# A change to a kernel

A Trainium2 kernel in raw Bass. Each change is traced through the code before it is run; then its result is given, and at the end why.

## The kernel

This version passes the check below.

~~~python
import concourse.bass as bass
from concourse import mybir
from contextlib import ExitStack
P = 128
def rectangles(n):
    room = -(-n * (n - 1) // 2 // P) * P
    for rows in range(n, 0, -1):
        found, j1, at = [], n, 0
        while j1 > 1:
            for r in range(min(rows, j1 - 1), 0, -1):
                rest = (j1 - r) * (j1 - r - 1) // 2
                left, step = j1 - r - 1, max(r - 1, 1)
                least = (left // step) * step * (step - 1) // 2
                if at + r * (j1 - 1) + rest + least <= room:
                    break
            found.append((j1 - r, j1, at))
            at += r * (j1 - 1)
            j1 -= r
        if at <= room:
            return found, room
    raise ValueError(n)
def chunk_rows(n_rows):
    return max(r for r in range(1, P + 1) if n_rows % r == 0)
def dlrm_tower(nc, cold_ids, hot_ids, dense, cold, hot, w_dense, w_pairs, b1, w2, b2, w3, out):
    fp32, fp32r, int32 = mybir.dt.float32, mybir.dt.float32r, mybir.dt.int32
    ACT, ALU = mybir.ActivationFunctionType, mybir.AluOpType
    B, D = dense.shape
    HOT = len(hot)
    NC = 1 + len(cold)
    N = NC + HOT
    H1, H2 = w2.shape[1] * P, w2.shape[2]
    M1, M2 = H1 // P, H2 // P
    SIDES = 2
    SB = SIDES * P
    STEPS = B // SB
    RECTANGLES, PLACES = rectangles(N)
    C = PLACES // P
    S = 32
    Q = 4
    GROUPS = [range(q, min(q + Q, NC)) for q in range(0, NC, Q)]
    NG = len(GROUPS)
    GATHERED = [len([slot for slot in group if slot]) for group in GROUPS]
    R = chunk_rows(hot[0].shape[0])
    CH = [t.shape[0] // R for t in hot]
    assert all(t.shape[0] % R == 0 for t in hot)
    PER_LOT = 512 // SB
    LOTS = [range(h, min(h + PER_LOT, HOT)) for h in range(0, HOT, PER_LOT)]
    NL = len(LOTS)
    OH = 2
    NT = 2
    VISITS = [("cold", side, q) for side in range(SIDES) for q in range(NG)] + [("hot", 0, lot) for lot in range(NL)]
    BANK = [n % NT for n in range(len(VISITS))]
    PER_STEP = [BANK.count(k) for k in range(NT)]
    PROLOGUE = [BANK[SIDES * NG:].count(k) for k in range(NT)]
    def visit(i, what, side, q):
        n = VISITS.index((what, side, q))
        k = BANK[n]
        return k, i * PER_STEP[k] + (PROLOGUE[k] + BANK[:n].count(k))
    def cold_filled(i, side, q):
        n = VISITS.index(("cold", side, q))
        k = BANK[n]
        return k, i * BANK[:SIDES * NG].count(k) + BANK[:n + 1].count(k)
    ctx = ExitStack()
    with ctx:
        def sb(name, shape, dt=fp32):
            return ctx.enter_context(nc.sbuf_tensor(name, shape, dt))
        def pb(name, shape):
            return ctx.enter_context(nc.psum_tensor(name, shape, fp32))
        def sem(name):
            return ctx.enter_context(nc.semaphore(name))
        idx = sb("idx", [P, STEPS * SIDES, NC - 1], int32)
        rows = [sb(f"rows{s}", [P, NC, D]) for s in range(SIDES)]
        featT = [sb(f"featT{s}", [P, P * N + S]) for s in range(SIDES)]
        pairs = [sb(f"pairs{s}", [P, PLACES]) for s in range(SIDES)]
        denseT = sb("denseT", [P, SB])
        ident = sb("ident", [P, P])
        sizes = sorted(set(CH))
        row_no_int = sb("row_no_int", [P, sum(sizes)], int32)
        row_no = sb("row_no", [P, sum(sizes)])
        ids_wide = sb("ids_wide", [P, HOT, SB], int32)
        onehot = [sb(f"onehot{o}", [P, max(CH[o::OH]), SB], fp32r) for o in range(OH)]
        table = [[sb(f"table{h}_{x}", [P, CH[h], D], fp32r) for x in ("high", "low")] for h in range(HOT)]
        wd = sb("wd", [P, H1])
        wp = sb("wp", [P, C, H1])
        w2s = sb("w2s", [P, M1, H2])
        w3s = sb("w3s", [P, M2])
        b1s = sb("b1s", [P, M1])
        b2s = sb("b2s", [P, M2])
        RAW_PLACES = 3
        RAW = max(max(CH) * D, H1)
        sizes_of = {"hid1": M1 * SB, "hid2": M2 * SB, "pairsT": C * SB, "square": (N - 1) * S}
        arena = sb("arena", [P, max(RAW_PLACES * RAW, sum(sizes_of.values()))])
        raw = [arena[:, k * RAW:(k + 1) * RAW] for k in range(RAW_PLACES)]
        view, at = {}, 0
        for name, size in sizes_of.items():
            view[name] = arena[:, at:at + size]
            at += size
        hid1 = view["hid1"].rearrange("p (m b) -> p m b", b=SB)
        hid2 = view["hid2"].rearrange("p (m b) -> p m b", b=SB)
        pairsT = view["pairsT"].rearrange("p (c b) -> p c b", b=SB)
        square = view["square"].rearrange("p (j i) -> p j i", i=S)
        y_row = sb("y_row", [1, B])
        bankT = [pb(f"bankT{k}", [P, 512]) for k in range(NT)]
        gram = [pb(f"gram{s}", [P, S, S]) for s in range(SIDES)]
        bankH = [pb(f"bankH{k}", [P, 512]) for k in range(2)]
        idx_loaded = sem("idx_loaded")
        ids_wide_loaded = sem("ids_wide_loaded")
        dense_loaded = [sem(f"dense_loaded{s}") for s in range(SIDES)]
        rows_loaded = [[sem(f"rows_loaded{s}_{q}") for q in range(NG)] for s in range(SIDES)]
        small_loaded = sem("small_loaded")
        raw_loaded = [sem(f"raw_loaded{k}") for k in range(RAW_PLACES)]
        high_ready = sem("high_ready")
        split_ready = sem("split_ready")
        wd_ready = sem("wd_ready")
        ident_zero = sem("ident_zero")
        ident_ready = sem("ident_ready")
        row_no_counted = sem("row_no_counted")
        row_no_ready = sem("row_no_ready")
        slack_ready = sem("slack_ready")
        bankT_full = [sem(f"bankT_full{k}") for k in range(NT)]
        bankT_free = [sem(f"bankT_free{k}") for k in range(NT)]
        onehot_ready = sem("onehot_ready")
        onehot_used = sem("onehot_used")
        denseT_ready = sem("denseT_ready")
        gram_full = sem("gram_full")
        square_ready = sem("square_ready")
        pairs_ready = sem("pairs_ready")
        pairsT_full = sem("pairsT_full")
        pairsT_ready = sem("pairsT_ready")
        hid1_full = sem("hid1_full")
        hid1_ready = sem("hid1_ready")
        hid2_full = sem("hid2_full")
        hid2_ready = sem("hid2_ready")
        y_full = sem("y_full")
        y_taken = sem("y_taken")
        y_stored = sem("y_stored")
        SMALL = 6
        dense_t = dense.rearrange("(t p) d -> t p d", p=P)
        block = ctx.enter_context(nc.Block())
        def by_sample(side):
            return featT[side][:, 0:P * N].rearrange("p (b n) -> p b n", n=N)
        def row_no_of(h, c):
            k = sum(size for size in sizes if size < CH[h]) + c
            return row_no[0:R, k:k + 1]
        def hidden1_at(m):
            return bankH[m // 2][:, (m % 2) * SB:(m % 2 + 1) * SB]
        def hidden2_at(m):
            return bankH[0][:, m * SB:(m + 1) * SB]
        def wait(eng, semaphore, value):
            if not isinstance(value, int) or value > 0:
                eng.wait_ge(semaphore, value)
        @block.sync
        def _(sp):
            def load_raw(n):
                k = n % RAW_PLACES
                wait(sp, split_ready, n - RAW_PLACES + 1)
                sp.dma_start(raw[k][0:R, 0:CH[n] * D], hot[n].rearrange("(p c) d -> p (c d)", p=R))\
                  .then_inc(raw_loaded[k], 16)
            def load_dense(i, side):
                sp.dma_start(rows[side][:, 0, :], dense_t[i * SIDES + side, :, :]).then_inc(dense_loaded[side], 16)
            def load_ids_wide(i):
                sp.dma_start(ids_wide[:, :, :].rearrange("p h b -> p (h b)"), hot_ids[i:i + 1, :].partition_broadcast(P))\
                  .then_inc(ids_wide_loaded, 16)
            sp.dma_start(idx[:, :, :].rearrange("p t f -> p (t f)"), cold_ids).then_inc(idx_loaded, 16)
            load_raw(0)
            load_ids_wide(0)
            load_raw(1)
            load_raw(2)
            load_dense(0, 0)
            load_dense(0, 1)
            for n in range(RAW_PLACES, HOT):
                load_raw(n)
            sp.dma_start(wd[:, :], w_dense[:, 0, :]).then_inc(small_loaded, 16)
            wait(sp, split_ready, HOT - RAW_PLACES + 1)
            sp.dma_start(raw[HOT % RAW_PLACES][:, 0:H1], w_dense[:, 1, :]).then_inc(raw_loaded[HOT % RAW_PLACES], 16)
            for dst, src in ((wp[:, :, :], w_pairs), (w2s[:, :, :], w2), (w3s[:, :], w3), (b1s[:, :], b1), (b2s[:, :], b2)):
                sp.dma_start(dst, src).then_inc(small_loaded, 16)
            for i in range(1, STEPS):
                sp.wait_ge(onehot_ready, i * HOT)
                load_ids_wide(i)
                for side in range(SIDES):
                    k, count = cold_filled(i - 1, side, 0)
                    sp.wait_ge(bankT_full[k], count)
                    load_dense(i, side)
            sp.wait_ge(y_taken, STEPS)
            sp.dma_start(out.rearrange("b a -> a b"), y_row[:, :]).then_inc(y_stored, 16)
            sp.wait_ge(y_stored, 16)
        @block.gpsimd
        def _(pool):
            nc.gpsimd.memset(ident[:, :], 0.0).then_inc(ident_zero, 1)
            at = 0
            for size in sizes:
                nc.gpsimd.iota(row_no_int[:, at:at + size], [[1, size]], base=0, channel_multiplier=size)\
                  .then_inc(row_no_counted, 1)
                at += size
            pool.wait_ge(ident_zero, 1)
            nc.gpsimd.affine_select(out=ident[:, :], in_=ident[:, :], compare_op=ALU.not_equal, fill=1.0,
                                    base=0, pattern=[[-1, P]], channel_multiplier=1).then_inc(ident_ready, 1)
            pool.wait_ge(idx_loaded, 16)
            for i in range(STEPS):
                for side in range(SIDES):
                    for q, group in enumerate(GROUPS):
                        if i:
                            k, count = cold_filled(i - 1, side, q)
                            pool.wait_ge(bankT_full[k], count)
                        for slot in group:
                            if slot:
                                nc.gpsimd.indirect_dma_start(
                                    rows[side][:, slot, :], None, cold[slot - 1][:, :],
                                    bass.IndirectOffsetOnAxis(ap=idx[:, i * SIDES + side, slot - 1:slot], axis=0),
                                ).then_inc(rows_loaded[side][q], 16)
        @block.tensor
        def _(pe):
            def hot_lot(i, lot):
                k, before = visit(i, "hot", 0, lot)
                wait(pe, bankT_free[k], before)
                for h in LOTS[lot]:
                    if isinstance(i, int) and i == -1:
                        pe.wait_ge(split_ready, h + 1)
                    pe.wait_ge(onehot_ready, (i + 1) * HOT + (h + 1))
                    o = bankT[k][:, (h - LOTS[lot][0]) * SB:(h - LOTS[lot][0] + 1) * SB]
                    for c in range(CH[h]):
                        for x in range(2):
                            last = nc.tensor.matmul(o, table[h][x][0:R, c, :], onehot[h % OH][0:R, c, :],
                                                    start=c == x == 0, stop=c == CH[h] - 1 and x == 1)
                    last.then_inc(onehot_used, 1)
            def transpose_group(i, side, q):
                k, before = visit(i, "cold", side, q)
                pe.wait_ge(rows_loaded[side][q], i * (16 * GATHERED[q]) + 16 * GATHERED[q])
                if q == 0:
                    pe.wait_ge(dense_loaded[side], i * 16 + 16)
                wait(pe, bankT_free[k], before)
                for n, slot in enumerate(GROUPS[q]):
                    last = nc.tensor.transpose(bankT[k][:, n * P:(n + 1) * P], rows[side][:, slot, :], ident[:, :])
                last.then_inc(bankT_full[k], 1)
            def products(i, side):
                upto = VISITS.index(("cold", side, NG - 1))
                for k in range(NT):
                    pe.wait_ge(bankT_free[k], i * PER_STEP[k] + (PROLOGUE[k] + BANK[:upto + 1].count(k)))
                x = featT[side]
                for g in range(S):
                    for a in range(P // S):
                        at = (a * S + g) * N
                        last = nc.tensor.matmul(gram[side][a * S:(a + 1) * S, g, 0:N - 1], x[:, at:at + S],
                                                x[:, at + 1:at + N], start=True, stop=True)
                last.then_inc(gram_full, 1)
            def transpose_pairs(i, side):
                pe.wait_ge(pairs_ready, i * SIDES + (side + 1))
                if side == 1:
                    wait(pe, y_taken, i)
                for c in range(C):
                    last = nc.tensor.transpose(bankH[side][:, c * P:(c + 1) * P], pairs[side][:, c * P:(c + 1) * P],
                                               ident[:, :])
                last.then_inc(pairsT_full, 1)
            def layer1(i, m):
                if m == 0:
                    pe.wait_ge(pairsT_ready, i * SIDES + SIDES)
                    pe.wait_ge(denseT_ready, i * SIDES + SIDES)
                o, w = hidden1_at(m), slice(m * P, (m + 1) * P)
                nc.tensor.matmul(o, wd[:, w], denseT[:, :], start=True, stop=False)
                for c in range(C):
                    last = nc.tensor.matmul(o, wp[:, c, w], pairsT[:, c, :], start=False, stop=c == C - 1)
                if m % 2:
                    last.then_inc(hid1_full, 1)
            def layer2(i):
                for m in range(M2):
                    w = slice(m * P, (m + 1) * P)
                    for c in range(M1):
                        if m == 0 and c % 2 == 0:
                            pe.wait_ge(hid1_ready, i * 2 + (c // 2 + 1))
                        last = nc.tensor.matmul(hidden2_at(m), w2s[:, c, w], hid1[:, c, :],
                                                start=c == 0, stop=c == M1 - 1)
                last.then_inc(hid2_full, 1)
            def layer3(i):
                pe.wait_ge(hid2_ready, i + 1)
                for c in range(M2):
                    last = nc.tensor.matmul(bankH[1][0:1, 0:SB], w3s[:, c:c + 1], hid2[:, c, :],
                                            start=c == 0, stop=c == M2 - 1)
                last.then_inc(y_full, 1)
            def step(i, last=False):
                def hot(lot):
                    if lot < NL and not last:
                        hot_lot(i, lot)
                for side in range(SIDES):
                    for q in range(NG):
                        transpose_group(i, side, q)
                for side in range(SIDES):
                    products(i, side)
                hot(0)
                for side in range(SIDES):
                    transpose_pairs(i, side)
                hot(1)
                layer1(i, 0)
                layer1(i, 1)
                hot(2)
                layer1(i, 2)
                layer1(i, 3)
                hot(3)
                layer2(i)
                hot(4)
                layer3(i)
            for side in range(SIDES):
                pe.wait_ge(slack_ready, side + 1)
            pe.wait_ge(ident_ready, 1)
            for lot in range(NL):
                hot_lot(-1, lot)
            pe.wait_ge(small_loaded, SMALL * 16)
            pe.wait_ge(wd_ready, 1)
            step(0)
            with pe.Fori(1, STEPS - 1) as i:
                step(i)
            step(STEPS - 1, last=True)
        def copy_group(i, eng, copy, side, q):
            k, count = cold_filled(i, side, q)
            eng.wait_ge(bankT_full[k], count)
            group = GROUPS[q]
            src = bankT[k][:, 0:len(group) * P].rearrange("p (n b) -> p n b", b=P)
            if q == 0:
                copy(denseT[:, side * P:(side + 1) * P], bankT[k][:, 0:P]).then_inc(denseT_ready, 1)
            copy(by_sample(side)[:, :, group[0]:group[-1] + 1].rearrange("p b n -> p n b"), src).then_inc(bankT_free[k], 1)
        def on_scalar(side, q):
            return q % 2 == 0
        @block.scalar
        def _(act):
            def high(n):
                k = n % RAW_PLACES
                act.wait_ge(raw_loaded[k], (n // RAW_PLACES + 1) * 16)
                nc.scalar.copy(table[n][0][0:R, :, :].rearrange("p c d -> p (c d)"), raw[k][0:R, 0:CH[n] * D])\
                  .then_inc(high_ready, 1)
            def copy_hot(i, lot):
                k, _ = visit(i, "hot", 0, lot)
                act.wait_ge(onehot_used, (i + 1) * HOT + (LOTS[lot][-1] + 1))
                group, first = LOTS[lot], NC + LOTS[lot][0]
                src = bankT[k][:, 0:len(group) * SB].rearrange("p (n s b) -> p n s b", s=SIDES, b=P)
                for side in range(SIDES):
                    last = nc.scalar.copy(by_sample(side)[:, :, first:first + len(group)].rearrange("p b n -> p n b"),
                                          src[:, :, side, :])
                last.then_inc(bankT_free[k], 1)
            def copy_pairs(i, side):
                act.wait_ge(pairsT_full, i * SIDES + (side + 1))
                nc.scalar.copy(pairsT[:, :, side * P:(side + 1) * P],
                               bankH[side][:, 0:C * P].rearrange("p (c b) -> p c b", b=P)).then_inc(pairsT_ready, 1)
            def hidden1(i, half):
                act.wait_ge(hid1_full, i * 2 + (half + 1))
                for m in (2 * half, 2 * half + 1):
                    last = nc.scalar.activation(hid1[:, m, :], hidden1_at(m), ACT.Relu, bias=b1s[:, m:m + 1])
                last.then_inc(hid1_ready, 1)
            def hidden2(i):
                act.wait_ge(hid2_full, i + 1)
                for m in range(M2):
                    last = nc.scalar.activation(hid2[:, m, :], hidden2_at(m), ACT.Relu, bias=b2s[:, m:m + 1])
                last.then_inc(hid2_ready, 1)
            def result(i):
                act.wait_ge(y_full, i + 1)
                nc.scalar.copy(y_row[:, bass.ds(i * SB, SB)], bankH[1][0:1, 0:SB]).then_inc(y_taken, 1)
            def step(i, last=False):
                def hot(lot):
                    if lot < NL and not last:
                        copy_hot(i, lot)
                for side in range(SIDES):
                    for q in range(NG):
                        if on_scalar(side, q):
                            copy_group(i, act, nc.scalar.copy, side, q)
                hot(0)
                for side in range(SIDES):
                    copy_pairs(i, side)
                hot(1)
                hidden1(i, 0)
                hot(2)
                hidden1(i, 1)
                hot(3)
                hidden2(i)
                hot(4)
                result(i)
            copied = 0
            for h in range(HOT):
                high(h)
                if h >= 2 and h % PER_LOT == 1:
                    copy_hot(-1, copied)
                    copied += 1
            for lot in range(copied, NL):
                copy_hot(-1, lot)
            act.wait_ge(small_loaded, SMALL * 16)
            act.wait_ge(split_ready, HOT)
            act.wait_ge(wd_ready, 1)
            for i in range(STEPS):
                step(i, last=i == STEPS - 1)
        @block.vector
        def _(dve):
            def low(n):
                k = n % RAW_PLACES
                dve.wait_ge(high_ready, n + 1)
                nc.vector.tensor_tensor(table[n][1][0:R, :, :].rearrange("p c d -> p (c d)"), raw[k][0:R, 0:CH[n] * D],
                                        table[n][0][0:R, :, :].rearrange("p c d -> p (c d)").bitcast(fp32), ALU.subtract)\
                  .then_inc(split_ready, 1)
            def onehots(i, h):
                if h == 0:
                    dve.wait_ge(ids_wide_loaded, i * 16 + 16)
                wait(dve, onehot_used, i * HOT + (h - OH + 1))
                for c in range(CH[h]):
                    last = nc.vector.tensor_scalar(onehot[h % OH][0:R, c, :], ids_wide[0:R, h, :], row_no_of(h, c), None,
                                                   ALU.is_equal)
                last.then_inc(onehot_ready, 1)
            def triangle(i, side):
                dve.wait_ge(gram_full, i * SIDES + (side + 1))
                wait(dve, pairs_ready, i * SIDES + side)
                nc.vector.transpose(square[:, :, :], gram[side][:, :, 0:N - 1].rearrange("p g j -> p j g"))\
                  .then_inc(square_ready, 1)
                wait(dve, pairsT_full, (i - 1) * SIDES + (side + 1))
                dve.wait_ge(square_ready, i * SIDES + (side + 1))
                for j0, j1, at in RECTANGLES:
                    width = j1 - 1
                    last = nc.vector.tensor_copy(
                        pairs[side][:, at:at + (j1 - j0) * width].rearrange("p (j i) -> p j i", i=width),
                        square[:, j0 - 1:j1 - 1, 0:width])
                last.then_inc(pairs_ready, 1)
            for side in range(SIDES):
                nc.vector.memset(featT[side][:, P * N:P * N + S], 0.0).then_inc(slack_ready, 1)
            dve.wait_ge(row_no_counted, len(sizes))
            nc.vector.tensor_copy(row_no[:, :], row_no_int[:, :]).then_inc(row_no_ready, 1)
            dve.wait_ge(row_no_ready, 1)
            for h in range(HOT):
                onehots(0, h)
                low(h)
            dve.wait_ge(raw_loaded[HOT % RAW_PLACES], (HOT // RAW_PLACES + 1) * 16)
            dve.wait_ge(small_loaded, SMALL * 16)
            nc.vector.tensor_tensor(wd[:, :], wd[:, :], raw[HOT % RAW_PLACES][:, 0:H1], ALU.add).then_inc(wd_ready, 1)
            dve.wait_ge(wd_ready, 1)
            for i in range(STEPS):
                if i < STEPS - 1:
                    for h in range(OH):
                        onehots(i + 1, h)
                for side in range(SIDES):
                    for q in range(NG):
                        if not on_scalar(side, q):
                            copy_group(i, dve, nc.vector.tensor_copy, side, q)
                for side in range(SIDES):
                    triangle(i, side)
                if i < STEPS - 1:
                    for h in range(OH, HOT):
                        onehots(i + 1, h)
N_TABLES = 26
N_HOT = 10
def kernel(**inputs):
    import numpy as _np
    import concourse.bacc as _bacc
    from concourse import mybir as _mybir
    from concourse.bass_utils import run_bass_kernel_spmd as _run
    dense, ids = _np.asarray(inputs["r_dense_features"]), _np.asarray(inputs["ids"])
    tables = [_np.asarray(inputs[f"tbl_{f}"]) for f in range(N_TABLES)]
    w1, w2, w3 = (_np.asarray(inputs[n]) for n in ("W_top1", "W_top2", "W_top3"))
    b, d, n, h1, h2 = *dense.shape, N_TABLES + 1, w1.shape[1], w2.shape[1]
    by_size = sorted(range(N_TABLES), key=lambda f: len(tables[f]))
    hot, cold = by_size[:N_HOT], sorted(by_size[N_HOT:])
    feature = [0] + [1 + f for f in cold + hot]
    found, places = rectangles(n)
    w_pairs = _np.zeros((places, h1), w1.dtype)
    row = {}
    for i in range(n):
        for j in range(i + 1, n):
            row[i, j] = d + len(row)
    for j0, j1, at in found:
        for j in range(j0, j1):
            for i in range(j):
                pair = tuple(sorted((feature[i], feature[j])))
                w_pairs[at + (j - j0) * (j1 - 1) + i] = w1[row[pair]]
    w_pairs = w_pairs.reshape(-1, P, h1).transpose(1, 0, 2)
    w_dense = _np.stack([w1[0:d], w1[d + len(row):]], axis=1)
    step = 2 * P
    arrays = {
        "cold_ids": ids[:, cold].reshape(b // P, P, -1).transpose(1, 0, 2).reshape(P, -1),
        "hot_ids": ids[:, hot].reshape(b // step, step, -1).transpose(0, 2, 1).reshape(b // step, -1),
        "dense": dense,
        **{f"tbl_{f}": tables[f] for f in range(N_TABLES)},
        "w_dense": w_dense, "w_pairs": w_pairs,
        "b1": _np.asarray(inputs["b_top1"]).reshape(-1, P).T,
        "w2": w2.reshape(-1, P, h2).transpose(1, 0, 2),
        "b2": _np.asarray(inputs["b_top2"]).reshape(-1, P).T,
        "w3": w3.reshape(-1, P).T,
    }
    nc = _bacc.Bacc("TRN2", target_bir_lowering=False, num_devices=1)
    given = {k: _np.ascontiguousarray(a) for k, a in arrays.items()}
    ap = {k: nc.dram_tensor(f"in_{k}", a.shape, _mybir.dt.from_np(a.dtype), kind="ExternalInput").ap()
          for k, a in given.items()}
    out = nc.dram_tensor("out_y", (dense.shape[0], 1), _mybir.dt.float32, kind="ExternalOutput").ap()
    dlrm_tower(nc, ap["cold_ids"], ap["hot_ids"], ap["dense"], [ap[f"tbl_{f}"] for f in cold],
               [ap[f"tbl_{f}"] for f in hot], ap["w_dense"], ap["w_pairs"],
               ap["b1"], ap["w2"], ap["b2"], ap["w3"], out)
    r = _run(nc, [{f"in_{k}": a for k, a in given.items()}], core_ids=[0])
    return r.results[0]["out_y"]
~~~

## The check

Each version is built for the chip and then run in the instruction-level simulator with its race detector on. The run must end, and the outputs must be finite and agree with the reference within bounds. A version can fail by a data race, a semaphore race, a deadlock, NaN or inf, wrong values, a read of memory that it has not written, or a refusal by the build. The simulator fills memory that was never written with NaN and refuses most reads of bytes that still belong to an earlier tile. The race detector takes semaphore waits and drains, with what follows from them, as order. Queue order serves between TensorE's matmuls and transposes, except in the row-tile case below; on another engine it does not order a compute instruction's write after an earlier compute instruction's read, whatever the distance. It also counts as data races, when nothing orders them, two engines on one PSUM bank and 32-partition quadrant, reads included; two matmuls from different row tiles of one tiling mode into one bank and quadrant; and two Pool instructions in which different Q7 cores both read or both write the same 16 partitions, the cores being counted from each operand's start partition. A wait on an engine's compute instruction covers its earlier compute instructions. Most reads of SBUF or PSUM bytes last written under another tensor's name are refused, padding included.

## Change 1, to the kernel above

~~~diff
--- before.py
+++ after.py
@@ -43,23 +43,37 @@
     R = chunk_rows(hot[0].shape[0])
     CH = [t.shape[0] // R for t in hot]
     assert all(t.shape[0] % R == 0 for t in hot)
-    PER_LOT = 512 // SB
-    LOTS = [range(h, min(h + PER_LOT, HOT)) for h in range(0, HOT, PER_LOT)]
+    LOTS, h = [], 0
+    while h < HOT:
+        n = 2 if h + 1 < HOT and CH[h + 1] == CH[h] else 1
+        LOTS.append(range(h, h + n))
+        h += n
     NL = len(LOTS)
-    OH = 2
+    PIECES = []
+    for lot, tables in enumerate(LOTS):
+        ch = CH[tables[0]]
+        for chunks in (range(0, ch // 2), range(ch // 2, ch)) if len(tables) > 1 else (range(ch),):
+            PIECES.append((lot, chunks))
+    NP = len(PIECES)
+    LAST_PIECE = [max(n for n, (of, _) in enumerate(PIECES) if of == lot) for lot in range(NL)]
+    RING = 3
+    PIECE = max(len(chunks) * len(LOTS[lot]) for lot, chunks in PIECES) * SB
     NT = 2
-    VISITS = [("cold", side, q) for side in range(SIDES) for q in range(NG)] + [("hot", 0, lot) for lot in range(NL)]
+    VISITS = [("cold", 0, 0), ("hot", 0, 0), ("cold", 0, 1), ("hot", 0, 1), ("cold", 0, 2), ("hot", 0, 2),
+              ("cold", 0, 3), ("cold", 0, 4), ("cold", 1, 0), ("hot", 0, 3), ("cold", 1, 1), ("cold", 1, 2),
+              ("hot", 0, 4), ("cold", 1, 3), ("cold", 1, 4)]
+    assert len(VISITS) == SIDES * NG + NL
     BANK = [n % NT for n in range(len(VISITS))]
     PER_STEP = [BANK.count(k) for k in range(NT)]
-    PROLOGUE = [BANK[SIDES * NG:].count(k) for k in range(NT)]
+    COLD_PER_STEP = [sum(BANK[n] == k for n, v in enumerate(VISITS) if v[0] == "cold") for k in range(NT)]
     def visit(i, what, side, q):
         n = VISITS.index((what, side, q))
         k = BANK[n]
-        return k, i * PER_STEP[k] + (PROLOGUE[k] + BANK[:n].count(k))
+        return k, i * PER_STEP[k] + BANK[:n].count(k)
     def cold_filled(i, side, q):
         n = VISITS.index(("cold", side, q))
         k = BANK[n]
-        return k, i * BANK[:SIDES * NG].count(k) + BANK[:n + 1].count(k)
+        return k, i * COLD_PER_STEP[k] + sum(BANK[m] == k for m in range(n + 1) if VISITS[m][0] == "cold")
     ctx = ExitStack()
     with ctx:
         def sb(name, shape, dt=fp32):
@@ -78,7 +92,7 @@
         row_no_int = sb("row_no_int", [P, sum(sizes)], int32)
         row_no = sb("row_no", [P, sum(sizes)])
         ids_wide = sb("ids_wide", [P, HOT, SB], int32)
-        onehot = [sb(f"onehot{o}", [P, max(CH[o::OH]), SB], fp32r) for o in range(OH)]
+        onehot = [sb(f"onehot{o}", [P, PIECE], fp32r) for o in range(RING)]
         table = [[sb(f"table{h}_{x}", [P, CH[h], D], fp32r) for x in ("high", "low")] for h in range(HOT)]
         wd = sb("wd", [P, H1])
         wp = sb("wp", [P, C, H1])
@@ -86,7 +100,8 @@
         w3s = sb("w3s", [P, M2])
         b1s = sb("b1s", [P, M1])
         b2s = sb("b2s", [P, M2])
-        RAW_PLACES = 3
+        y_row = sb("y_row", [1, 2, SB])
+        RAW_PLACES = 5
         RAW = max(max(CH) * D, H1)
         sizes_of = {"hid1": M1 * SB, "hid2": M2 * SB, "pairsT": C * SB, "square": (N - 1) * S}
         arena = sb("arena", [P, max(RAW_PLACES * RAW, sum(sizes_of.values()))])
@@ -99,12 +114,11 @@
         hid2 = view["hid2"].rearrange("p (m b) -> p m b", b=SB)
         pairsT = view["pairsT"].rearrange("p (c b) -> p c b", b=SB)
         square = view["square"].rearrange("p (j i) -> p j i", i=S)
-        y_row = sb("y_row", [1, B])
         bankT = [pb(f"bankT{k}", [P, 512]) for k in range(NT)]
         gram = [pb(f"gram{s}", [P, S, S]) for s in range(SIDES)]
         bankH = [pb(f"bankH{k}", [P, 512]) for k in range(2)]
         idx_loaded = sem("idx_loaded")
-        ids_wide_loaded = sem("ids_wide_loaded")
+        ids_loaded = [sem(f"ids_loaded{lot}") for lot in range(NL)]
         dense_loaded = [sem(f"dense_loaded{s}") for s in range(SIDES)]
         rows_loaded = [[sem(f"rows_loaded{s}_{q}") for q in range(NG)] for s in range(SIDES)]
         small_loaded = sem("small_loaded")
@@ -157,16 +171,28 @@
                 sp.dma_start(raw[k][0:R, 0:CH[n] * D], hot[n].rearrange("(p c) d -> p (c d)", p=R))\
                   .then_inc(raw_loaded[k], 16)
             def load_dense(i, side):
+                if i:
+                    k, count = cold_filled(i - 1, side, 0)
+                    sp.wait_ge(bankT_full[k], count)
                 sp.dma_start(rows[side][:, 0, :], dense_t[i * SIDES + side, :, :]).then_inc(dense_loaded[side], 16)
-            def load_ids_wide(i):
-                sp.dma_start(ids_wide[:, :, :].rearrange("p h b -> p (h b)"), hot_ids[i:i + 1, :].partition_broadcast(P))\
-                  .then_inc(ids_wide_loaded, 16)
+            def load_ids(i, lot):
+                wait(sp, onehot_ready, (i - 1) * NP + LAST_PIECE[lot] + 1 if i else 0)
+                h0, h1 = LOTS[lot][0], LOTS[lot][-1] + 1
+                sp.dma_start(ids_wide[:, h0:h1, :].rearrange("p h b -> p (h b)"),
+                             hot_ids[i:i + 1, h0 * SB:h1 * SB].partition_broadcast(P)).then_inc(ids_loaded[lot], 16)
+            def store(i):
+                sp.wait_ge(y_taken, i + 1)
+                sp.dma_start(out[i * SB:(i + 1) * SB, :].rearrange("b a -> a b"), y_row[:, i % 2, :]).then_inc(y_stored, 16)
             sp.dma_start(idx[:, :, :].rearrange("p t f -> p (t f)"), cold_ids).then_inc(idx_loaded, 16)
+            load_ids(0, 0)
             load_raw(0)
-            load_ids_wide(0)
             load_raw(1)
+            load_dense(0, 0)
             load_raw(2)
-            load_dense(0, 0)
+            load_raw(3)
+            load_raw(4)
+            for lot in range(1, NL):
+                load_ids(0, lot)
             load_dense(0, 1)
             for n in range(RAW_PLACES, HOT):
                 load_raw(n)
@@ -176,15 +202,18 @@
             for dst, src in ((wp[:, :, :], w_pairs), (w2s[:, :, :], w2), (w3s[:, :], w3), (b1s[:, :], b1), (b2s[:, :], b2)):
                 sp.dma_start(dst, src).then_inc(small_loaded, 16)
             for i in range(1, STEPS):
-                sp.wait_ge(onehot_ready, i * HOT)
-                load_ids_wide(i)
-                for side in range(SIDES):
-                    k, count = cold_filled(i - 1, side, 0)
-                    sp.wait_ge(bankT_full[k], count)
-                    load_dense(i, side)
-            sp.wait_ge(y_taken, STEPS)
-            sp.dma_start(out.rearrange("b a -> a b"), y_row[:, :]).then_inc(y_stored, 16)
-            sp.wait_ge(y_stored, 16)
+                load_dense(i, 0)
+                load_ids(i, 0)
+                load_ids(i, 1)
+                load_ids(i, 2)
+                load_dense(i, 1)
+                load_ids(i, 3)
+                load_ids(i, 4)
+                if i > 1:
+                    store(i - 2)
+            store(STEPS - 2)
+            store(STEPS - 1)
+            sp.wait_ge(y_stored, STEPS * 16)
         @block.gpsimd
         def _(pool):
             nc.gpsimd.memset(ident[:, :], 0.0).then_inc(ident_zero, 1)
@@ -214,15 +243,22 @@
             def hot_lot(i, lot):
                 k, before = visit(i, "hot", 0, lot)
                 wait(pe, bankT_free[k], before)
-                for h in LOTS[lot]:
-                    if isinstance(i, int) and i == -1:
-                        pe.wait_ge(split_ready, h + 1)
-                    pe.wait_ge(onehot_ready, (i + 1) * HOT + (h + 1))
-                    o = bankT[k][:, (h - LOTS[lot][0]) * SB:(h - LOTS[lot][0] + 1) * SB]
-                    for c in range(CH[h]):
-                        for x in range(2):
-                            last = nc.tensor.matmul(o, table[h][x][0:R, c, :], onehot[h % OH][0:R, c, :],
-                                                    start=c == x == 0, stop=c == CH[h] - 1 and x == 1)
+                begun = False
+                for n, (of, chunks) in enumerate(PIECES):
+                    if of != lot:
+                        continue
+                    pe.wait_ge(onehot_ready, i * NP + (n + 1))
+                    for t, h in enumerate(LOTS[lot]):
+                        if isinstance(i, int) and i == 0:
+                            pe.wait_ge(split_ready, h + 1)
+                        o = bankT[k][:, t * SB:(t + 1) * SB]
+                        for m, c in enumerate(chunks):
+                            at = (m * len(LOTS[lot]) + t) * SB
+                            for x in range(2):
+                                last = nc.tensor.matmul(o, table[h][x][0:R, c, :], onehot[n % RING][0:R, at:at + SB],
+                                                        start=not begun, stop=c == CH[h] - 1 and x == 1,
+                                                        skip_group_check=True)
+                                begun = True
                     last.then_inc(onehot_used, 1)
             def transpose_group(i, side, q):
                 k, before = visit(i, "cold", side, q)
@@ -234,9 +270,11 @@
                     last = nc.tensor.transpose(bankT[k][:, n * P:(n + 1) * P], rows[side][:, slot, :], ident[:, :])
                 last.then_inc(bankT_full[k], 1)
             def products(i, side):
-                upto = VISITS.index(("cold", side, NG - 1))
+                upto = VISITS.index(("cold", 0, 4) if side == 0 else ("cold", 1, 4))
+                if side == 0:
+                    upto = VISITS.index(("hot", 0, NL - 1))
                 for k in range(NT):
-                    pe.wait_ge(bankT_free[k], i * PER_STEP[k] + (PROLOGUE[k] + BANK[:upto + 1].count(k)))
+                    pe.wait_ge(bankT_free[k], i * PER_STEP[k] + BANK[:upto + 1].count(k))
                 x = featT[side]
                 for g in range(S):
                     for a in range(P // S):
@@ -255,7 +293,7 @@
             def layer1(i, m):
                 if m == 0:
                     pe.wait_ge(pairsT_ready, i * SIDES + SIDES)
-                    pe.wait_ge(denseT_ready, i * SIDES + SIDES)
+                    pe.wait_ge(denseT_ready, i + 1)
                 o, w = hidden1_at(m), slice(m * P, (m + 1) * P)
                 nc.tensor.matmul(o, wd[:, w], denseT[:, :], start=True, stop=False)
                 for c in range(C):
@@ -277,49 +315,53 @@
                     last = nc.tensor.matmul(bankH[1][0:1, 0:SB], w3s[:, c:c + 1], hid2[:, c, :],
                                             start=c == 0, stop=c == M2 - 1)
                 last.then_inc(y_full, 1)
-            def step(i, last=False):
-                def hot(lot):
-                    if lot < NL and not last:
-                        hot_lot(i, lot)
-                for side in range(SIDES):
-                    for q in range(NG):
-                        transpose_group(i, side, q)
-                for side in range(SIDES):
-                    products(i, side)
-                hot(0)
-                for side in range(SIDES):
-                    transpose_pairs(i, side)
-                hot(1)
-                layer1(i, 0)
-                layer1(i, 1)
-                hot(2)
-                layer1(i, 2)
-                layer1(i, 3)
-                hot(3)
-                layer2(i)
-                hot(4)
-                layer3(i)
+            def step(i, first=False):
+                b = i - 1
+                transpose_group(i, 0, 0)
+                hot_lot(i, 0)
+                transpose_group(i, 0, 1)
+                hot_lot(i, 1)
+                transpose_group(i, 0, 2)
+                if not first:
+                    transpose_pairs(b, 0)
+                    transpose_pairs(b, 1)
+                hot_lot(i, 2)
+                transpose_group(i, 0, 3)
+                if not first:
+                    layer1(b, 0)
+                    layer1(b, 1)
+                transpose_group(i, 0, 4)
+                transpose_group(i, 1, 0)
+                hot_lot(i, 3)
+                transpose_group(i, 1, 1)
+                if not first:
+                    layer1(b, 2)
+                    layer1(b, 3)
+                transpose_group(i, 1, 2)
+                hot_lot(i, 4)
+                if not first:
+                    layer2(b)
+                transpose_group(i, 1, 3)
+                transpose_group(i, 1, 4)
+                products(i, 0)
+                if not first:
+                    layer3(b)
+                products(i, 1)
             for side in range(SIDES):
                 pe.wait_ge(slack_ready, side + 1)
             pe.wait_ge(ident_ready, 1)
-            for lot in range(NL):
-                hot_lot(-1, lot)
+            step(0, first=True)
             pe.wait_ge(small_loaded, SMALL * 16)
             pe.wait_ge(wd_ready, 1)
-            step(0)
-            with pe.Fori(1, STEPS - 1) as i:
+            with pe.Fori(1, STEPS) as i:
                 step(i)
-            step(STEPS - 1, last=True)
-        def copy_group(i, eng, copy, side, q):
-            k, count = cold_filled(i, side, q)
-            eng.wait_ge(bankT_full[k], count)
-            group = GROUPS[q]
-            src = bankT[k][:, 0:len(group) * P].rearrange("p (n b) -> p n b", b=P)
-            if q == 0:
-                copy(denseT[:, side * P:(side + 1) * P], bankT[k][:, 0:P]).then_inc(denseT_ready, 1)
-            copy(by_sample(side)[:, :, group[0]:group[-1] + 1].rearrange("p b n -> p n b"), src).then_inc(bankT_free[k], 1)
-        def on_scalar(side, q):
-            return q % 2 == 0
+            last = STEPS - 1
+            transpose_pairs(last, 0)
+            transpose_pairs(last, 1)
+            for m in range(M1):
+                layer1(last, m)
+            layer2(last)
+            layer3(last)
         @block.scalar
         def _(act):
             def high(n):
@@ -327,15 +369,27 @@
                 act.wait_ge(raw_loaded[k], (n // RAW_PLACES + 1) * 16)
                 nc.scalar.copy(table[n][0][0:R, :, :].rearrange("p c d -> p (c d)"), raw[k][0:R, 0:CH[n] * D])\
                   .then_inc(high_ready, 1)
+            def copy_cold(i, side, q):
+                k, count = cold_filled(i, side, q)
+                act.wait_ge(bankT_full[k], count)
+                group = GROUPS[q]
+                nc.scalar.copy(by_sample(side)[:, :, group[0]:group[-1] + 1].rearrange("p b n -> p n b"),
+                               bankT[k][:, 0:len(group) * P].rearrange("p (n b) -> p n b", b=P)).then_inc(bankT_free[k], 1)
             def copy_hot(i, lot):
                 k, _ = visit(i, "hot", 0, lot)
-                act.wait_ge(onehot_used, (i + 1) * HOT + (LOTS[lot][-1] + 1))
+                act.wait_ge(onehot_used, i * NP + LAST_PIECE[lot] + 1)
                 group, first = LOTS[lot], NC + LOTS[lot][0]
                 src = bankT[k][:, 0:len(group) * SB].rearrange("p (n s b) -> p n s b", s=SIDES, b=P)
                 for side in range(SIDES):
                     last = nc.scalar.copy(by_sample(side)[:, :, first:first + len(group)].rearrange("p b n -> p n b"),
                                           src[:, :, side, :])
                 last.then_inc(bankT_free[k], 1)
+            def copy_dense(i):
+                for side in range(SIDES):
+                    k, before = visit(i, "cold", side, 0)
+                    act.wait_ge(bankT_free[k], before + 1)
+                    last = nc.scalar.copy(denseT[:, side * P:(side + 1) * P], by_sample(side)[:, :, 0])
+                last.then_inc(denseT_ready, 1)
             def copy_pairs(i, side):
                 act.wait_ge(pairsT_full, i * SIDES + (side + 1))
                 nc.scalar.copy(pairsT[:, :, side * P:(side + 1) * P],
@@ -352,39 +406,69 @@
                 last.then_inc(hid2_ready, 1)
             def result(i):
                 act.wait_ge(y_full, i + 1)
-                nc.scalar.copy(y_row[:, bass.ds(i * SB, SB)], bankH[1][0:1, 0:SB]).then_inc(y_taken, 1)
-            def step(i, last=False):
-                def hot(lot):
-                    if lot < NL and not last:
-                        copy_hot(i, lot)
-                for side in range(SIDES):
-                    for q in range(NG):
-                        if on_scalar(side, q):
-                            copy_group(i, act, nc.scalar.copy, side, q)
-                hot(0)
-                for side in range(SIDES):
-                    copy_pairs(i, side)
-                hot(1)
-                hidden1(i, 0)
-                hot(2)
-                hidden1(i, 1)
-                hot(3)
-                hidden2(i)
-                hot(4)
-                result(i)
-            copied = 0
-            for h in range(HOT):
+                wait(act, y_stored, (i - 1) * 16)
+                nc.scalar.copy(y_row[:, i % 2, :], bankH[1][0:1, 0:SB]).then_inc(y_taken, 1)
+            def step(i):
+                b = i - 1
+                act.wait_ge(denseT_ready, i)
+                copy_cold(i, 0, 0)
+                copy_hot(i, 0)
+                copy_cold(i, 0, 1)
+                copy_hot(i, 1)
+                copy_cold(i, 0, 2)
+                copy_pairs(b, 0)
+                copy_pairs(b, 1)
+                copy_hot(i, 2)
+                copy_cold(i, 0, 3)
+                hidden1(b, 0)
+                copy_cold(i, 0, 4)
+                copy_cold(i, 1, 0)
+                copy_hot(i, 3)
+                copy_cold(i, 1, 1)
+                hidden1(b, 1)
+                copy_cold(i, 1, 2)
+                copy_hot(i, 4)
+                hidden2(b)
+                copy_cold(i, 1, 3)
+                copy_cold(i, 1, 4)
+                result(b)
+                copy_dense(i)
+            for h in (0, 1):
                 high(h)
-                if h >= 2 and h % PER_LOT == 1:
-                    copy_hot(-1, copied)
-                    copied += 1
-            for lot in range(copied, NL):
-                copy_hot(-1, lot)
+            copy_cold(0, 0, 0)
+            for h in (2, 3):
+                high(h)
+            copy_hot(0, 0)
+            copy_cold(0, 0, 1)
+            for h in (4, 5):
+                high(h)
+            copy_hot(0, 1)
+            copy_cold(0, 0, 2)
+            for h in range(6, HOT):
+                high(h)
+            copy_hot(0, 2)
+            copy_cold(0, 0, 3)
+            copy_cold(0, 0, 4)
+            copy_cold(0, 1, 0)
+            copy_hot(0, 3)
+            copy_cold(0, 1, 1)
+            copy_cold(0, 1, 2)
+            copy_hot(0, 4)
+            copy_cold(0, 1, 3)
+            copy_cold(0, 1, 4)
+            copy_dense(0)
             act.wait_ge(small_loaded, SMALL * 16)
             act.wait_ge(split_ready, HOT)
             act.wait_ge(wd_ready, 1)
-            for i in range(STEPS):
-                step(i, last=i == STEPS - 1)
+            for i in range(1, STEPS):
+                step(i)
+            last = STEPS - 1
+            copy_pairs(last, 0)
+            copy_pairs(last, 1)
+            hidden1(last, 0)
+            hidden1(last, 1)
+            hidden2(last)
+            result(last)
         @block.vector
         def _(dve):
             def low(n):
@@ -393,13 +477,20 @@
                 nc.vector.tensor_tensor(table[n][1][0:R, :, :].rearrange("p c d -> p (c d)"), raw[k][0:R, 0:CH[n] * D],
                                         table[n][0][0:R, :, :].rearrange("p c d -> p (c d)").bitcast(fp32), ALU.subtract)\
                   .then_inc(split_ready, 1)
-            def onehots(i, h):
-                if h == 0:
-                    dve.wait_ge(ids_wide_loaded, i * 16 + 16)
-                wait(dve, onehot_used, i * HOT + (h - OH + 1))
-                for c in range(CH[h]):
-                    last = nc.vector.tensor_scalar(onehot[h % OH][0:R, c, :], ids_wide[0:R, h, :], row_no_of(h, c), None,
-                                                   ALU.is_equal)
+            def piece(i, n):
+                lot, chunks = PIECES[n]
+                dve.wait_ge(ids_loaded[lot], i * 16 + 16)
+                same = [m for m in range(n) if m % RING == n % RING]
+                if same:
+                    dve.wait_ge(onehot_used, i * NP + same[-1] + 1)
+                elif i:
+                    dve.wait_ge(onehot_used, (i - 1) * NP + max(m for m in range(NP) if m % RING == n % RING) + 1)
+                h0, h1 = LOTS[lot][0], LOTS[lot][-1] + 1
+                width = (h1 - h0) * SB
+                for m, c in enumerate(chunks):
+                    last = nc.vector.tensor_scalar(onehot[n % RING][0:R, m * width:(m + 1) * width],
+                                                   ids_wide[0:R, h0:h1, :].rearrange("p h b -> p (h b)"),
+                                                   row_no_of(h0, c), None, ALU.is_equal)
                 last.then_inc(onehot_ready, 1)
             def triangle(i, side):
                 dve.wait_ge(gram_full, i * SIDES + (side + 1))
@@ -419,28 +510,28 @@
             dve.wait_ge(row_no_counted, len(sizes))
             nc.vector.tensor_copy(row_no[:, :], row_no_int[:, :]).then_inc(row_no_ready, 1)
             dve.wait_ge(row_no_ready, 1)
-            for h in range(HOT):
-                onehots(0, h)
-                low(h)
+            made = 0
+            for lot in range(NL):
+                for h in LOTS[lot]:
+                    low(h)
+                while made <= LAST_PIECE[lot]:
+                    piece(0, made)
+                    made += 1
             dve.wait_ge(raw_loaded[HOT % RAW_PLACES], (HOT // RAW_PLACES + 1) * 16)
             dve.wait_ge(small_loaded, SMALL * 16)
             nc.vector.tensor_tensor(wd[:, :], wd[:, :], raw[HOT % RAW_PLACES][:, 0:H1], ALU.add).then_inc(wd_ready, 1)
             dve.wait_ge(wd_ready, 1)
             for i in range(STEPS):
                 if i < STEPS - 1:
-                    for h in range(OH):
-                        onehots(i + 1, h)
-                for side in range(SIDES):
-                    for q in range(NG):
-                        if not on_scalar(side, q):
-                            copy_group(i, dve, nc.vector.tensor_copy, side, q)
+                    for n in range(RING):
+                        piece(i + 1, n)
                 for side in range(SIDES):
                     triangle(i, side)
                 if i < STEPS - 1:
-                    for h in range(OH, HOT):
-                        onehots(i + 1, h)
+                    for n in range(RING, NP):
+                        piece(i + 1, n)
 N_TABLES = 26
-N_HOT = 10
+N_HOT = 9
 def kernel(**inputs):
     import numpy as _np
     import concourse.bacc as _bacc
~~~

### Trace

1. Hunks in order.
- Lots: `LOTS` pairs tables of equal `CH`. New `PIECES`, `RING = 3`, `LAST_PIECE`. `VISITS` is one interleaved order of 15, with counts from `PER_STEP` and `COLD_PER_STEP`.
- SBUF: `onehot` is three flat slots, `y_row` becomes `[1, 2, SB]`, `RAW_PLACES` goes 3 to 5, and `ids_loaded` is one semaphore per lot.
- SP: per-lot id loads and a `store(i)` per step on `y_stored`.
- PE: `hot_lot` by pieces with one start per bank, `products` with new bounds, and `step` runs the MLP of step b = i-1.
- ACT: takes all bankT copies, `copy_dense`, and a two-slot `result`.
- DVE: `piece` replaces `onehots` and no longer copies groups.
- Host: `N_HOT` goes 10 to 9.

2. Shapes. HOT = 9, NC = 18, N = 27 as before, so `rectangles` is unchanged. Groups are 4, 4, 4, 4, 2, so NG = 5. The assert `len(VISITS) == SIDES * NG + NL` needs NL = 5, hence four pairs and one single, and NP = 9 pieces. Table sizes are not printed, so neither `CH` nor the SBUF total can be formed. A pair with `CH` = 1 would give an empty piece, but that cannot be decided from the printed lines.

3. Bank counts. Even visits use bank 0 (8) and odd visits bank 1 (7). Cold visits are 0,2,4,6,8,10,14 on bank 0 (7) and 7,11,13 on bank 1 (3). The PE step issues cold00, hot0, cold01, hot1, cold02, hot2, cold03, cold04, cold10, hot3, cold11, cold12, hot4, cold13, cold14, the order of `VISITS`. ACT copies in the same order. Visit 14 and the next step's visit 0 are both bank 0: `before` = (i+1)*8 waits for the copy of 14. This closes.

4. Accumulation. `start=not begun` is set only on the lot's first matmul. Does the second table's half add to stale data? The Trainium skill's PSUM page says a first_mm matmul clears the bits of the whole bank in its quadrants, so the second table's first write overwrites columns 256..511. Later chunks find bits set and add. Pieces of one lot have no other bankT write between them. This closes.

5. Ring. Piece n uses slot n % 3. Step i, n = 3 waits `onehot_used` >= 9i+1 (piece 0). For n = 0 in step i it waits 9(i-1)+7, the use of piece 6. n = 8 waits 9i+6, piece 5. PE increments once per piece, so the counts agree.

6. Id loads. `load_ids(i, lot)` waits `(i - 1) * NP + LAST_PIECE[lot] + 1`, the last DVE read of that lot. Each lot has its own semaphore and DVE consumes load i before load i+1 is issued, so `i * 16 + 16` is met by one DMA at a time.

7. Prologue deadlock? ACT does high 0,1, cold00, high 2,3, hot0, cold01, high 4,5, hot1, cold02, high 6..8. DVE needs high 0,1 for pieces 0,1, then high 2,3 for 2,3, with piece 3 needing piece 0 used. PE hot0 gets those. `load_raw(8)` waits `split_ready` 4, given by low(3). The w_dense load waits 9-5+1 = 5, place 4, and its readers wait 32. `load_dense(0, 1)` precedes every blocking raw load. No cycle is found with pairs first; a single earlier only lowers the need.

8. Arena aliases. `square` is written by DVE after all nine lows, which followed all nine highs, and after its wait on `wd_ready`. ACT writes `pairsT` and `hid1` only after `split_ready` HOT and `wd_ready`. All are views of one `arena`. This closes.

9. featT. Side 0 products wait BANK[:13], that is 7 and 6, covering all side 0 groups and hot4. Side 1 products wait 8 and 7. The next overwrite, copy_cold(i+1,0,0), waits on a PE transpose issued after both products, and a wait on a PE instruction covers earlier ones. `copy_dense(i)` reads column 0, and `act.wait_ge(denseT_ready, i)` in the next step orders that read before the next write.

10. denseT and bankH. `copy_dense(i)` follows `result(i-1)`, whose `y_full` wait covers layer1(i-1). `transpose_pairs(b, 0)` writes bankH[0] after layer3(b-1) waited `hid2_ready`. Side 1 waits `y_taken` >= b, after result(b-1). layer1(b,0) waits both `pairsT_ready` counts. layer2 waits `hid1_ready`. Clean. Triangle(i) waits `pairsT_full` of step i-1, issued in PE step i before products(i), so no cycle.

11. Output stores. ACT: `wait(act, y_stored, (i - 1) * 16)` then `nc.scalar.copy(y_row[:, i % 2, :], ...)`. SP: `sp.wait_ge(y_taken, i + 1)` then the DMA with `.then_inc(y_stored, 16)`. Trips: result(0) and result(1) do not wait. result(2) rewrites slot 0 and waits 16, meant as completion of store(0). Can another increment fill that 16?
- store(0) is issued in SP trip i = 2 and store(1) in trip i = 3.
- Between them SP waits only on `bankT_full` and `onehot_ready`, neither of which descends from `y_stored`.
- store(1) waits `y_taken` 2, from result(1), which waited on nothing of `y_stored` (value 0).
- result(2) needs PE step 3 and is later than result(1), so store(1) may be issued before result(2)'s wait.

12. Therefore store(0) and store(1) may be in flight together on one semaphore. The Trainium skill's DMA page states that completion is not FIFO per issuing engine, and that two in-flight DMAs sharing a semaphore can let a wait pass early. The value 16 at result(2) can come from store(1), or from a mix, with store(0) still reading slot 0.

13. Does any later wait repair it? A middle trip, result(5), waits 64 for stores 0..3. store(4) waits `y_taken` 5, and result(4) only established 48, stores 0..2. So store(3) and store(4) overlap the same way. The last `sp.wait_ge(y_stored, STEPS * 16)` counts everything and is sound, but does not cover the intermediate waits. SP's queue order gives no completion order. The suspicion stands.

14. Other semaphores that are waited on part way: `dense_loaded` is separate per side and each load follows the PE's use of the previous one; `rows_loaded` waits whole groups, refilled after `bankT_full`; `raw_loaded` is per place and refilled after `split_ready`; `small_loaded` waits its full total. Only `y_stored` is shared by overlapping DMAs with a partial wait.

15. Weighing. The banks, ring, aliases and prologue order close. The fault is `wait(act, y_stored, (i - 1) * 16)`, which different stores' increments can meet, from step 2 on. It is a missing order on every schedule. The write to `y_row` slot i % 2 against the store's read is its consequence, a data race second in rank. The unknown `CH` and SBUF total leave a small build risk. The forecast is a semaphore race on `y_stored`.

Verdict before the run: it fails with a semaphore race (chance of passing: 10 in 100).

### Result

The version failed with a semaphore race.

~~~text
SemaphoreRace: Activation (I-2470) waits for semaphore $150 y_stored >= 16, which can be met by SP (I-110) (incremented it to 16) and also by SP (I-126) (incremented it to 32): on hardware the wait may pass after either.
~~~

## Trying a fix

Steps 11 to 13 found this fault. The message's `y_stored >= 16` is the Activation wait in `result(2)`. The SP increments to 16 and 32 are the completions of `store(0)` and `store(1)`. Each `y_row` slot needs its own semaphore, counted by that slot's stores.

~~~diff
--- before.py
+++ after.py
@@ -148,5 +148,5 @@
         y_full = sem("y_full")
         y_taken = sem("y_taken")
-        y_stored = sem("y_stored")
+        y_stored = [sem(f"y_stored{s}") for s in range(2)]
         SMALL = 6
         dense_t = dense.rearrange("(t p) d -> t p d", p=P)
@@ -183,5 +183,5 @@
             def store(i):
                 sp.wait_ge(y_taken, i + 1)
-                sp.dma_start(out[i * SB:(i + 1) * SB, :].rearrange("b a -> a b"), y_row[:, i % 2, :]).then_inc(y_stored, 16)
+                sp.dma_start(out[i * SB:(i + 1) * SB, :].rearrange("b a -> a b"), y_row[:, i % 2, :]).then_inc(y_stored[i % 2], 16)
             sp.dma_start(idx[:, :, :].rearrange("p t f -> p (t f)"), cold_ids).then_inc(idx_loaded, 16)
             load_ids(0, 0)
@@ -214,5 +214,6 @@
             store(STEPS - 2)
             store(STEPS - 1)
-            sp.wait_ge(y_stored, STEPS * 16)
+            for s in range(2):
+                wait(sp, y_stored[s], (STEPS + 1 - s) // 2 * 16)
         @block.gpsimd
         def _(pool):
@@ -407,5 +408,5 @@
             def result(i):
                 act.wait_ge(y_full, i + 1)
-                wait(act, y_stored, (i - 1) * 16)
+                wait(act, y_stored[i % 2], i // 2 * 16)
                 nc.scalar.copy(y_row[:, i % 2, :], bankH[1][0:1, 0:SB]).then_inc(y_taken, 1)
             def step(i):
~~~

Before `result(i)`, its slot has had i // 2 stores, so the wait names all of them. `store(i)` follows `result(i)` through `y_taken`, so no two stores of one semaphore are in flight together. The final waits split `STEPS` between the slots. Both engines use Python integers here, and one semaphore is added. The waits point back two steps, so no cycle arises. The remaining risk is a second fault that the first message hid. Chance of passing: 86 in 100.

The patched version passed the check.

The patched version passed the check; it was not run on a chip. The patch cures the fault: each part-way wait now counts one slot's stores. Stores of the two slots may still overlap, and neither order nor any part of the change is given up. The four edits were tested only together. `(STEPS + 1 - s) // 2 * 16` counts a slot's stores for odd and even `STEPS`, but the run tested one `STEPS`. The try says that each slot needs its own semaphore. That is one cure; issuing each store only after the earlier store's completion would also remove the race, at the price of their overlap.

## Why change 1 failed

The deciding rule: when several DMAs raise one semaphore, an increment of theirs that a wait does not count is safe only when it is ordered after the wait or after the increments that the wait counts. The second store's increment is ordered after neither. The Trainium skill's DMA page says that completion is not FIFO per issuing engine.

Before the change, `y_row` was `[1, B]`. Each `result` wrote its own columns, and the single store waited for `y_taken` to reach `STEPS`, so no columns were rewritten.

A chip could be harmed: the copy may overwrite `y_row` slot 0 while store(0) still reads it, sending later results to the wrong output rows (not run). The DMA page reports the early pass of a shared semaphore on trn2.

The trace in hindsight. Steps 11 to 13 decided it, and the later overlap of store(3) and store(4) in step 13 holds when recounted. Step 2 left `CH` and the SBUF total open because the table sizes are not printed. The pass of the patched version settles those build doubts for this check, and the checker found no fault in the bank counts, ring, aliases or prologue order. The fault that step 15 ranked second, the unordered rewrite of `y_row`, comes from the same wait and is absent from the patched version.

To carry over. When several DMAs raise one semaphore and a wait names only part of the total, check whether a DMA that the wait does not count can be in flight before the wait passes. It is safe if its increment is ordered after the wait or after the increments that the wait counts. If it is ordered after neither, add such an order or give each buffer slot its own semaphore.
